# First raw-Bass version of the whole decoder layer: software-pipelined self- and cross-attention in one block, then a routed expert FFN in a second block

A Trainium2 kernel in raw Bass, reviewed for correctness before it was run.

## The reference

~~~python
import numpy as np
import jax
import jax.numpy as jnp
def _softmax(x, axis=-1):
    return jax.nn.softmax(x, axis=axis)
def _gelu(x):
    return jax.nn.gelu(x, approximate=True)
def _silu(x):
    return jax.nn.silu(x)
def _sigmoid(x):
    return jax.nn.sigmoid(x)
def _layernorm(x, axis=-1, eps=1e-05):
    m = jnp.mean(x, axis=axis, keepdims=True)
    v = jnp.var(x, axis=axis, keepdims=True)
    return (x - m) / jnp.sqrt(v + eps)
def _scatter_add(tgt, idx, src, axis=0):
    return tgt.at[idx].add(src)
def _segment_sum(src, seg, n):
    return jax.ops.segment_sum(src, seg, n)
kernel_name = 'mk_decoder_postln_d1_seqx_r8_94738b'
def setup_inputs(seed: int=0):
    np.random.seed(seed)
    _w = jnp.asarray
    def _rec_inputs():
        import jax
        import jax.numpy as jnp
        _rk = jax.random.key(seed)
        x = -0.0002928 + 1 * jax.random.normal(jax.random.fold_in(_rk, 1), (8, 256, 128), jnp.float32)
        _lenS = 256 - jax.random.randint(jax.random.fold_in(_rk, 7), (8,), 0, max(1, 256 // 4) + 1, jnp.int32)
        _lenS2 = 512 - jax.random.randint(jax.random.fold_in(_rk, 8), (8,), 0, max(1, 512 // 4) + 1, jnp.int32)
        _ctx_1024P = jax.random.normal(jax.random.fold_in(_rk, 11), (8, 16, 128), jnp.float32)
        _ctx_1024c = jax.random.dirichlet(jax.random.fold_in(_rk, 511), 0.3 * jnp.ones((16,), jnp.float32), (8, 512))
        _ctx_1024t = jnp.einsum('bsk,bkd->bsd', _ctx_1024c, _ctx_1024P)
        _ctx_1024t = _ctx_1024t * jax.lax.rsqrt(jnp.mean(jnp.square(_ctx_1024t)) + 1e-12) * 0.953939
        ctx_1024 = -1.39393e-06 + 0.999914 * (_ctx_1024t + 0.3 * jax.random.normal(jax.random.fold_in(_rk, 611), (8, 512, 128), jnp.float32))
        return (x, ctx_1024)
    x, ctx_1024 = _rec_inputs()
    def _L0_attn_setup():
        import jax, jax.numpy as jnp
        import numpy as np
        DIM = 128
        NUM_HEADS = 16
        HEAD_DIM = DIM // NUM_HEADS
        key = jax.random.key(seed)
        ks = jax.random.split(key, 9)
        s = 1.0 / np.sqrt(DIM)
        return {'x': jax.random.normal(ks[0], (2, 512, DIM), dtype=jnp.float32), 'Wq': jax.random.normal(ks[1], (DIM, DIM), dtype=jnp.float32) * s, 'bq': jnp.zeros((DIM,), dtype=jnp.float32), 'Wk': jax.random.normal(ks[2], (DIM, DIM), dtype=jnp.float32) * s, 'bk': jnp.zeros((DIM,), dtype=jnp.float32), 'Wv': jax.random.normal(ks[3], (DIM, DIM), dtype=jnp.float32) * s, 'bv': jnp.zeros((DIM,), dtype=jnp.float32), 'Wo': jax.random.normal(ks[4], (DIM, DIM), dtype=jnp.float32) * s, 'bo': jnp.zeros((DIM,), dtype=jnp.float32)}
    _L0_attn_all = _L0_attn_setup()
    _L0_attn_in = {k: v for k, v in _L0_attn_all.items() if k in ('Wq', 'bq', 'Wk', 'bk', 'Wv', 'bv', 'Wo', 'bo')}
    del _L0_attn_all
    def _L0_xattn_setup():
        import jax, jax.numpy as jnp
        import numpy as np
        from math import sqrt
        D_MODEL = 128
        N_HEADS = 16
        E = D_MODEL // N_HEADS
        key = jax.random.key(seed)
        ks = jax.random.split(key, 11)
        B, L, S = (2, 256, 256)
        s = 1.0 / sqrt(D_MODEL)
        return {'queries': jax.random.normal(ks[0], (B, L, D_MODEL), jnp.float32), 'keys': jax.random.normal(ks[1], (B, S, D_MODEL), jnp.float32), 'values': jax.random.normal(ks[2], (B, S, D_MODEL), jnp.float32), 'Wq': jax.random.normal(ks[3], (D_MODEL, D_MODEL), jnp.float32) * s, 'bq': jnp.zeros((D_MODEL,), jnp.float32), 'Wk': jax.random.normal(ks[4], (D_MODEL, D_MODEL), jnp.float32) * s, 'bk': jnp.zeros((D_MODEL,), jnp.float32), 'Wv': jax.random.normal(ks[5], (D_MODEL, D_MODEL), jnp.float32) * s, 'bv': jnp.zeros((D_MODEL,), jnp.float32), 'Wo': jax.random.normal(ks[6], (D_MODEL, D_MODEL), jnp.float32) * s, 'bo': jnp.zeros((D_MODEL,), jnp.float32)}
    _L0_xattn_all = _L0_xattn_setup()
    _L0_xattn_in = {k: v for k, v in _L0_xattn_all.items() if k in ('Wq', 'bq', 'Wk', 'bk', 'Wv', 'bv', 'Wo', 'bo')}
    del _L0_xattn_all
    def _L0_ffn_setup():
        import jax, jax.numpy as jnp
        import numpy as np
        S, B, H, I, E = (64, 2, 128, 352, 8)
        key = jax.random.key(seed)
        ks = jax.random.split(key, 5)
        return {'hidden_states': jax.random.normal(ks[0], (S, B, H), dtype=jnp.float32), 'router_w': jax.random.normal(ks[1], (E, H), dtype=jnp.float32) * 0.02, 'gate_w': jax.random.normal(ks[2], (E, I, H), dtype=jnp.float32) * 0.02, 'up_w': jax.random.normal(ks[3], (E, I, H), dtype=jnp.float32) * 0.02, 'down_w': jax.random.normal(ks[4], (E, H, I), dtype=jnp.float32) * 0.02}
    _L0_ffn_all = _L0_ffn_setup()
    _L0_ffn_in = {k: v for k, v in _L0_ffn_all.items() if k in ('router_w', 'gate_w', 'up_w', 'down_w')}
    del _L0_ffn_all
    return {'x': x, 'ctx_1024': ctx_1024, 'L0_attn_Wq': _L0_attn_in['Wq'], 'L0_attn_bq': _L0_attn_in['bq'], 'L0_attn_Wk': _L0_attn_in['Wk'], 'L0_attn_bk': _L0_attn_in['bk'], 'L0_attn_Wv': _L0_attn_in['Wv'], 'L0_attn_bv': _L0_attn_in['bv'], 'L0_attn_Wo': _L0_attn_in['Wo'], 'L0_attn_bo': _L0_attn_in['bo'], 'L0_xattn_Wq': _L0_xattn_in['Wq'], 'L0_xattn_bq': _L0_xattn_in['bq'], 'L0_xattn_Wk': _L0_xattn_in['Wk'], 'L0_xattn_bk': _L0_xattn_in['bk'], 'L0_xattn_Wv': _L0_xattn_in['Wv'], 'L0_xattn_bv': _L0_xattn_in['bv'], 'L0_xattn_Wo': _L0_xattn_in['Wo'], 'L0_xattn_bo': _L0_xattn_in['bo'], 'L0_ffn_router_w': _L0_ffn_in['router_w'], 'L0_ffn_gate_w': _L0_ffn_in['gate_w'], 'L0_ffn_up_w': _L0_ffn_in['up_w'], 'L0_ffn_down_w': _L0_ffn_in['down_w']}
def reference(x, ctx_1024, L0_attn_Wq, L0_attn_bq, L0_attn_Wk, L0_attn_bk, L0_attn_Wv, L0_attn_bv, L0_attn_Wo, L0_attn_bo, L0_xattn_Wq, L0_xattn_bq, L0_xattn_Wk, L0_xattn_bk, L0_xattn_Wv, L0_xattn_bv, L0_xattn_Wo, L0_xattn_bo, L0_ffn_router_w, L0_ffn_gate_w, L0_ffn_up_w, L0_ffn_down_w):
    import jax
    import jax.numpy as jnp
    def _L0_attn_ref(x, Wq, bq, Wk, bk, Wv, bv, Wo, bo):
        import jax, jax.numpy as jnp
        import numpy as np
        DIM = 128
        NUM_HEADS = 16
        HEAD_DIM = DIM // NUM_HEADS
        q = jnp.einsum('bsd,df->bsf', x, Wq) + bq
        k = jnp.einsum('bsd,df->bsf', x, Wk) + bk
        v = jnp.einsum('bsd,df->bsf', x, Wv) + bv
        scale = 1.0 / np.sqrt(HEAD_DIM)
        scores = jnp.einsum('bqd,bkd->bqk', q, k) * scale
        attn = jax.nn.softmax(scores, axis=-1)
        out = jnp.einsum('bqk,bkd->bqd', attn, v)
        return jnp.einsum('bsd,df->bsf', out, Wo) + bo
    def _L0_xattn_ref(queries, keys, values, Wq, bq, Wk, bk, Wv, bv, Wo, bo):
        import jax, jax.numpy as jnp
        import numpy as np
        from math import sqrt
        D_MODEL = 128
        N_HEADS = 16
        E = D_MODEL // N_HEADS
        B, L, _ = queries.shape
        S = keys.shape[1]
        H = N_HEADS
        q = (queries @ Wq + bq).reshape(B, L, H, E)
        k = (keys @ Wk + bk).reshape(B, S, H, E)
        v = (values @ Wv + bv).reshape(B, S, H, E)
        scale = 1.0 / sqrt(E)
        scores = jnp.einsum('blhe,bshe->bhls', q, k)
        A = jax.nn.softmax(scale * scores, axis=-1)
        V = jnp.einsum('bhls,bshd->blhd', A, v)
        out = V.reshape(B, L, H * E) @ Wo + bo
        return out
    def _L0_ffn_ref(hidden_states, router_w, gate_w, up_w, down_w):
        import jax, jax.numpy as jnp
        import numpy as np
        S, B, H, I, E = (64, 2, 128, 352, 8)
        router_logits = jnp.einsum('sbh,eh->sbe', hidden_states, router_w)
        routing_indices = jnp.argmax(router_logits, axis=-1)
        out = jnp.zeros_like(hidden_states)
        for e in range(E):
            mask = (routing_indices == e)[..., None]
            xe = jnp.where(mask, hidden_states, 0.0)
            g = jnp.einsum('sbh,ih->sbi', xe, gate_w[e])
            u = jnp.einsum('sbh,ih->sbi', xe, up_w[e])
            ye = jnp.einsum('sbi,hi->sbh', jax.nn.silu(g) * u, down_w[e])
            out = out + jnp.where(mask, ye, 0.0)
        return out
    x = _layernorm(x + _L0_attn_ref(x, L0_attn_Wq, L0_attn_bq, L0_attn_Wk, L0_attn_bk, L0_attn_Wv, L0_attn_bv, L0_attn_Wo, L0_attn_bo), axis=-1)
    x = _layernorm(x + _L0_xattn_ref(x, ctx_1024, ctx_1024, L0_xattn_Wq, L0_xattn_bq, L0_xattn_Wk, L0_xattn_bk, L0_xattn_Wv, L0_xattn_bv, L0_xattn_Wo, L0_xattn_bo), axis=-1)
    x = _layernorm(x + _L0_ffn_ref(x, L0_ffn_router_w, L0_ffn_gate_w, L0_ffn_up_w, L0_ffn_down_w), axis=-1)
    return x
_drawn_inputs = setup_inputs
def setup_inputs(seed=0):
    import zlib
    import numpy as np
    out = dict(_drawn_inputs(seed))
    spreads = {'L0_attn_bq': (0.0, 0.1),
     'L0_attn_bk': (0.0, 0.8),
     'L0_attn_bv': (0.0, 0.1),
     'L0_attn_bo': (0.0, 0.1),
     'L0_xattn_bq': (0.0, 0.364),
     'L0_xattn_bk': (0.0, 0.8),
     'L0_xattn_bv': (0.0, 0.1),
     'L0_xattn_bo': (0.0, 0.1)}
    factors = {'L0_ffn_router_w': 6.194,
     'L0_ffn_gate_w': 5.883,
     'L0_ffn_up_w': 5.857,
     'L0_ffn_down_w': 5.84}
    for name, (base, spread) in spreads.items():
        noise = np.random.default_rng([zlib.crc32(name.encode()), seed]).standard_normal(out[name].shape)
        drawn = base * np.exp(spread * noise) if base else spread * noise
        out[name] = jnp.asarray(drawn.astype(out[name].dtype))
    for name, factor in factors.items():
        out[name] = (out[name] * factor).astype(out[name].dtype)
    return out
~~~

## The kernel

A first version; none has passed the check yet.

The kernel runs one post-LN decoder layer for eight batches. Attention is a four-stage pipeline in which trip `i` handles self-attention for batch `i+2`, the cross projections for `i+1`, cross scores and PV for `i`, and the closing steps for `i-1`. All small matmuls share PSUM banks X and Y through `filled`/`taken` counters. Cross scores use a high/low float32r split stacked along the contraction axis, a fixed exponent shift of 30, and a ones column in V for the denominator. The second block buckets tokens by argmax expert into 23 padded tiles, runs each tile through its expert, normalises, and scatters rows to `out`.

~~~python
from contextlib import ExitStack
import concourse.bass as bass
from concourse import mybir
F32 = mybir.dt.float32
F32R = mybir.dt.float32r
I32 = mybir.dt.int32
U32 = mybir.dt.uint32
ALU = mybir.AluOpType
ACT = mybir.ActivationFunctionType
AX = mybir.AxisListType
P = 128
LN_EPS = 1e-5
H, E = 16, 8
G, J = 4, 4
SCALE = 1.0 / float(E) ** 0.5
CEILING = 30.0
CH = 16
END = ("T0", "T1", "aT", "y2", "x2T", "lg")
PROJ = ("k2", "q2", "v2", "nq", "nk")
SELF = ("qk1", "v1", "s1", "p1T", "o1", "y1", "x1T")
SLOTS = {0: (("k2", "Y"),), 1: (("q2", "X"), ("T0", "X"), ("T1", "Y")), 2: (("qk1", "X"),), 3: (("v2", "Y"), ("aT", "X")),
         4: (("v1", "Y"),), 5: (("y2", "X"),), 6: (("s1", "Y"),), 7: (("nq", "X"),), 8: (("p1T", "Y"),), 9: (("nk", "X"),),
         10: (("o1", "Y"),), 11: (("x2T", "X"), ("y1", "Y")), 12: (("lg", "X"),), 14: (("x1T", "Y"),)}
ORDER = tuple(s for n in range(CH) for s in SLOTS.get(n, ()))
BANK = dict(ORDER)
LOOP = (2, 6)
def parts(i, B):
    return (END if 1 <= i <= B else ()) + (PROJ if 0 <= i + 1 < B else ()) + (SELF if 0 <= i + 2 < B else ())
def fill_numbers(B):
    at, count = {}, {"X": 0, "Y": 0}
    for i in range(-2, B + 1):
        for step, bank in ORDER:
            if step in parts(i, B):
                count[bank] += 1
                at[step, i] = count[bank]
    return at
def attention(nc, ctx, w, io):
    B, S, D = io["x"].shape
    SC = io["ctxT"].shape[1] // B
    QT, KT = S // P, SC // P
    x_t = io["x"].rearrange("b (t p) d -> b p t d", p=P)
    at = fill_numbers(B)
    lo, hi = LOOP
    def number(step, i, back=0):
        if isinstance(i, int):
            return at[step, i - back]
        first = at[step, lo - back]
        each = at[step, lo + 1] - at[step, lo]
        return first + each * (i - lo)
    for step, _ in ORDER:
        for back in (0, 1):
            assert all(at[step, n - back] - at[step, lo - back] == (at[step, lo + 1] - at[step, lo]) * (n - lo)
                       for n in range(lo, hi))
    def sb(name, shape, dt=F32):
        return ctx.enter_context(nc.sbuf_tensor(name, shape, dt))
    def sem(name):
        return ctx.enter_context(nc.semaphore(name))
    xTb = sb("xTb", [P, S])
    xrow = sb("xrow", [P, QT, D])
    xb = sb("xb", [P, QT, D])
    qkT1 = sb("qkT1", [P, 2, S])
    v1 = sb("v1", [P, QT, D])
    negmax1 = sb("negmax1", [P, QT])
    shift1 = sb("shift1", [P, QT])
    p1 = sb("p1", [P, QT, S])
    sum1 = sb("sum1", [P, QT])
    rsum1 = sb("rsum1", [P, QT])
    p1T = sb("p1T", [P, QT, S])
    o1T = sb("o1T", [P, S])
    t1 = sb("t1", [P, QT, D])
    st1 = sb("st1", [P, QT, 6])
    mv1 = sb("mv1", [P, QT, 2])
    ve1 = sb("ve1", [P, QT])
    rstd1 = sb("rstd1", [P, QT])
    x1 = sb("x1", [P, QT, D])
    x1b = sb("x1b", [P, B, QT, D])
    x1T = sb("x1T", [P, S])
    ctxb = sb("ctxb", [P, SC])
    qsplit = sb("qsplit", [P, 2, S], F32R)
    ksplit = sb("ksplit", [P, 2, SC], F32R)
    sq = sb("sq", [P, S], F32R)
    sk = sb("sk", [P, SC], F32R)
    kst = sb("kst", [P, 2, G, SC], F32R)
    qrep = sb("qrep", [P, G, S])
    qst = sb("qst", [P, 2, G, J, S], F32R)
    vaug = sb("vaug", [P, 2, KT, H, 32])
    NP2 = 4
    p2 = sb("p2", [P, NP2, J * S])
    oS = sb("oS", [P, G, S])
    rden = sb("rden", [P, QT, H])
    att = sb("att", [P, QT, H, E])
    aT = sb("aT", [P, S])
    t2 = sb("t2", [P, QT, D])
    st2 = sb("st2", [P, QT, 6])
    mv2 = sb("mv2", [P, QT, 2])
    ve2 = sb("ve2", [P, QT])
    rstd2 = sb("rstd2", [P, QT])
    x2s = sb("x2s", [P, QT, D])
    x2T = sb("x2T", [P, S])
    half = sb("half", [P, QT])
    qd = nc.dram_tensor("q_parts", [2, P, S], F32).ap()
    kd = nc.dram_tensor("k_parts", [2, P, SC], F32).ap()
    psS = ctx.enter_context(nc.psum_tensor("psS", [P, 2, J * S], F32))
    psO = ctx.enter_context(nc.psum_tensor("psO", [P, G, S], F32))
    psX = ctx.enter_context(nc.psum_tensor("psX", [P, 512], F32))
    psY = ctx.enter_context(nc.psum_tensor("psY", [P, 512], F32))
    ps = {"X": psX, "Y": psY}
    filled = {"X": sem("X_filled"), "Y": sem("Y_filled")}
    taken = {"X": sem("X_taken"), "Y": sem("Y_taken")}
    xT_in, xrow_in, ctx_in = sem("xT_in"), sem("xrow_in"), sem("ctx_in")
    xb_ready, rstd1_ready, x1b_ready, rstd2_ready, x2_stored = (
        sem(n) for n in ("xb_ready", "rstd1_ready", "x1b_ready", "rstd2_ready", "x2_stored"))
    negmax_ready, shift_ready, rsum_ready = sem("negmax_ready"), sem("shift_ready"), sem("rsum_ready")
    t1_ready, st1_ready, mv1_ready, ve1_ready, x1_ready = (
        sem(n) for n in ("t1_ready", "st1_ready", "mv1_ready", "ve1_ready", "x1_ready"))
    t2_ready, st2_ready, mv2_ready, ve2_ready, x2_ready = (
        sem(n) for n in ("t2_ready", "st2_ready", "mv2_ready", "ve2_ready", "x2_ready"))
    qhigh_ready, khigh_ready, rden_ready = sem("qhigh_ready"), sem("khigh_ready"), sem("rden_ready")
    sq_ready, sk_ready = sem("sq_ready"), sem("sk_ready")
    heads_ready, vaug_cleared = sem("heads_ready"), sem("vaug_cleared")
    kd_in, qd_in, kst_in, qrep_in, qst_ready = (sem(n) for n in ("kd_in", "qd_in", "kst_in", "qrep_in", "qst_ready"))
    scores_done, probs_ready, pv_done, o_taken = (sem(n) for n in ("scores_done", "probs_ready", "pv_done", "o_taken"))
    block = ctx.enter_context(nc.Block())
    def rounds(eng, one):
        for i in range(-2, lo):
            one(i, i % 2, parts(i, B))
        with eng.Fori(0, (hi - lo) // 2) as r:
            for p in range(2):
                one(lo + p + 2 * r, p, parts(lo, B))
        for i in range(hi, B + 1):
            one(i, i % 2, parts(i, B))
    @block.sync
    def _(sp):
        for dst, src in w["loads"]:
            sp.dma_start(dst, src).then_inc(w["sem"], 16)
        def one(i, p, steps):
            later = not isinstance(i, int) or i > -2
            if "qk1" in steps:
                if later:
                    sp.wait_ge(filled["Y"], number("v1", i, 1))
                sp.dma_start(xTb[:], io["xT"][:, bass.ds((i + 2) * S, S)]).then_inc(xT_in, 16)
                if later:
                    sp.wait_ge(xb_ready, i + 2)
                sp.dma_start(xrow[:], x_t[bass.ds(i + 2, 1)].rearrange("b p t d -> p (b t) d")).then_inc(xrow_in, 16)
            if isinstance(i, int) and i == 0:
                sp.wait_ge(w["empty_ready"], 3)
                for dst, src in w["background"]:
                    sp.dma_start(dst, src).then_inc(w["background_in"], 16)
            if "k2" in steps:
                if not isinstance(i, int) or i > -1:
                    sp.wait_ge(filled["Y"], number("v2", i, 1))
                sp.dma_start(ctxb[:], io["ctxT"][:, bass.ds((i + 1) * SC, SC)]).then_inc(ctx_in, 16)
                q = 1 - p
                if not isinstance(i, int) or i >= 0:
                    sp.wait_ge(kst_in, 64 * (i + 1))
                    sp.wait_ge(qrep_in, 64 * (i + 1))
                sp.wait_ge(taken["Y"], number("k2", i))
                sp.dma_start(kd.rearrange("c p s -> p c s"), ksplit[:].bitcast(F32)).then_inc(kd_in, 16)
                sp.wait_ge(taken["X"], number("q2", i))
                sp.dma_start(qd.rearrange("c p s -> p c s"), qsplit[:].bitcast(F32)).then_inc(qd_in, 16)
                sp.wait_ge(kd_in, 16 * (i + 2))
                if not isinstance(i, int) or i >= 1:
                    sp.wait_ge(scores_done, CH * i)
                for c in range(4):
                    sp.dma_start(kst[32 * c:32 * c + 32, q].bitcast(F32),
                                 kd[c % 2].rearrange("(g r) s -> r g s", g=G)).then_inc(kst_in, 16)
                sp.wait_ge(qd_in, 16 * (i + 2))
                if not isinstance(i, int) or i >= 0:
                    sp.wait_ge(qst_ready, i + 1)
                for c in range(4):
                    sp.dma_start(qrep[32 * c:32 * c + 32],
                                 qd[c // 2].rearrange("(g r) s -> r g s", g=G)).then_inc(qrep_in, 16)
        rounds(sp, one)
    @block.tensor
    def _(pe):
        def mm(out_, l, r, start=True, stop=True, **k):
            return nc.tensor.matmul(out_, l, r, start=start, stop=stop, **k)
        def step(name, i, p):
            bank = ps[BANK[name]]
            fill = number(name, i)
            if not isinstance(fill, int) or fill > 1:
                pe.wait_ge(taken[BANK[name]], fill - 1)
            if name == "qk1":
                pe.wait_ge(xT_in, 16 * (i + 3))
                mm(bank[:, 0:S], w["wqk1"][:, 0], xTb[:])
                last = mm(bank[:, S:2 * S], w["wqk1"][:, 1], xTb[:])
            elif name == "v1":
                for n in range(QT):
                    last = mm(bank[:, n * D:(n + 1) * D], xTb[:, n * P:(n + 1) * P], w["wv1"][:])
            elif name == "s1":
                pe.wait_ge(taken["X"], number("qk1", i))
                for n in range(QT):
                    last = mm(bank[:, n * S:(n + 1) * S], qkT1[:, 0, n * P:(n + 1) * P], qkT1[:, 1, :])
            elif name == "p1T":
                for kt in range(QT):
                    for n in range(QT):
                        last = nc.tensor.transpose(bank[:, kt * S + n * P:kt * S + (n + 1) * P],
                                                   p1[:, n, kt * P:(kt + 1) * P], w["ident"])
            elif name == "o1":
                for kt in range(QT):
                    last = mm(bank[:, 0:S], v1[:, kt, :], p1T[:, kt, :], start=kt == 0, stop=kt == QT - 1)
            elif name == "y1":
                for n in range(QT):
                    last = mm(bank[:, n * D:(n + 1) * D], o1T[:, n * P:(n + 1) * P], w["wo1"][:])
            elif name == "x1T":
                pe.wait_ge(x1_ready, i + 3)
                for n in range(QT):
                    last = nc.tensor.transpose(bank[:, n * P:(n + 1) * P], x1[:, n, :], w["ident"])
            elif name == "q2":
                pe.wait_ge(taken["Y"], number("x1T", i, 1))
                last = mm(bank[:, 0:S], w["wq2"][:], x1T[:])
            elif name == "k2":
                pe.wait_ge(ctx_in, 16 * (i + 2))
                last = mm(bank[:], w["wk2"][:], ctxb[:])
            elif name == "v2":
                for n in range(KT):
                    last = mm(bank[:, n * D:(n + 1) * D], ctxb[:, n * P:(n + 1) * P], w["wv2"][:])
            elif name == "nq":
                pe.wait_ge(sq_ready, i + 2)
                last = mm(bank[:, 0:S], w["heads"][:], sq[:])
            elif name == "nk":
                pe.wait_ge(sk_ready, i + 2)
                last = mm(bank[:], w["heads"][:], sk[:])
            elif name in ("T0", "T1"):
                n = int(name == "T1")
                pe.wait_ge(o_taken, 2 * i)
                for g in range(G):
                    last = nc.tensor.transpose(bank[:, g * P:(g + 1) * P], oS[:, g, n * P:(n + 1) * P], w["ident"])
            elif name == "aT":
                pe.wait_ge(taken["Y"], number("T1", i))
                for n in range(QT):
                    last = nc.tensor.transpose(bank[:, n * P:(n + 1) * P], att[:, n].rearrange("p h e -> p (h e)"), w["ident"])
            elif name == "y2":
                pe.wait_ge(taken["X"], number("aT", i))
                for n in range(QT):
                    last = mm(bank[:, n * D:(n + 1) * D], aT[:, n * P:(n + 1) * P], w["wo2"][:])
            elif name == "x2T":
                pe.wait_ge(x2_ready, i)
                for n in range(QT):
                    last = nc.tensor.transpose(bank[:, n * P:(n + 1) * P], x2s[:, n, :], w["ident"])
            else:
                pe.wait_ge(taken["X"], number("x2T", i))
                for n in range(QT):
                    last = mm(bank[:, 8 * n:8 * n + 8], x2T[:, n * P:(n + 1) * P], w["router"][:])
            last.then_inc(filled[BANK[name]], 1)
        def scores(i, p, c):
            g, kt = c // KT, c % KT
            if c == 0:
                pe.wait_ge(kst_in, 64 * (i + 1))
                pe.wait_ge(qst_ready, i + 1)
            if c >= 2 or not isinstance(i, int) or i > 0:
                pe.wait_ge(probs_ready, CH * i + c - 1)
            for jj in range(J // 2):
                last = mm(psS[:, c % 2, jj * 2 * S:(jj + 1) * 2 * S], kst[:, p, g, kt * P:(kt + 1) * P],
                          qst[:, p, g, 2 * jj:2 * jj + 2, :])
            last.then_inc(scores_done, 1)
        def times_v(i, p, c):
            g, kt = c // KT, c % KT
            if c % 8 == 0 and (not isinstance(i, int) or i > 0):
                pe.wait_ge(o_taken, 2 * i - 1 + c // 8)
            pe.wait_ge(probs_ready, CH * i + c + 1)
            for j in range(J):
                last = mm(psO[32 * j:32 * j + 32, g, :], vaug[:, p, kt, G * g + j, :], p2[:, c % NP2, j * S:(j + 1) * S],
                          start=kt == 0, stop=kt == KT - 1, tile_position=(0, 32 * j), skip_group_check=True)
            last.then_inc(pv_done, 1)
        def one(i, p, steps):
            cross = not isinstance(i, int) or 0 <= i < B
            for c in range(CH):
                if cross and c + 1 < CH:
                    scores(i, p, c + 1)
                if cross and c == CH - 1 and "k2" in steps:
                    scores(i + 1, 1 - p, 0)
                for name, _ in SLOTS.get(c, ()):
                    if name in steps:
                        step(name, i, p)
                if cross:
                    times_v(i, p, c)
            if isinstance(i, int) and i == -1:
                scores(0, 0, 0)
        pe.wait_ge(w["sem"], w["n"])
        pe.wait_ge(heads_ready, 1)
        pe.wait_ge(vaug_cleared, 2)
        rounds(pe, one)
    @block.scalar
    def _(act):
        def one(i, p, steps):
            cross = not isinstance(i, int) or 0 <= i < B
            for c in range(CH):
                if cross:
                    act.wait_ge(scores_done, CH * i + c + 1)
                    if c >= NP2 or not isinstance(i, int) or i > 0:
                        act.wait_ge(pv_done, CH * i + c + 1 - NP2)
                    nc.scalar.activation(p2[:, c % NP2, :], psS[:, c % 2, :], ACT.Exp, scale=SCALE,
                                         bias=-CEILING).then_inc(probs_ready, 1)
                if c == 3 and "qk1" in steps:
                    act.wait_ge(filled["X"], number("qk1", i))
                    nc.scalar.activation(qkT1[:, 0, :], psX[:, 0:S], ACT.Identity, bias=w["bcol"][:, 0:1])
                    nc.scalar.activation(qkT1[:, 1, :], psX[:, S:2 * S], ACT.Identity,
                                         bias=w["bcol"][:, 1:2]).then_inc(taken["X"], 1)
                if c == 7 and "s1" in steps:
                    act.wait_ge(shift_ready, i + 3)
                    for n in range(QT):
                        last = nc.scalar.activation(p1[:, n, :], psY[:, n * S:(n + 1) * S], ACT.Exp, scale=SCALE,
                                                    bias=shift1[:, n:n + 1], accum_out=sum1[:, n:n + 1])
                    last.then_inc(taken["Y"], 1)
        act.wait_ge(w["sem"], w["n"])
        rounds(act, one)
    @block.vector
    def _(dve):
        V = nc.vector
        def read(name, i):
            dve.wait_ge(filled[BANK[name]], number(name, i))
            return ps[BANK[name]]
        def took(name, ins):
            ins.then_inc(taken[BANK[name]], 1)
        def split(name, i, dst, n, bias, high_ready):
            bank = read(name, i)
            V.tensor_scalar(dst[:, 0, :], bank[:, 0:n], bias, None, ALU.add).then_inc(high_ready, 1)
            dve.wait_ge(high_ready, i + 2)
            took(name, V.scalar_tensor_tensor(dst[:, 1, :], bank[:, 0:n], bias, dst[:, 0, :].bitcast(F32),
                                              ALU.add, ALU.subtract))
        def statistics(src, src_ready, st, st_ready, mv, mv_ready, ve, ve_ready, count):
            dve.wait_ge(src_ready, count)
            for n in range(QT):
                last = V.bn_stats(st[:, n, :], src[:, n, :])
            last.then_inc(st_ready, 1)
            dve.wait_ge(st_ready, count)
            for n in range(QT):
                last = V.bn_aggr(mv[:, n, :], st[:, n, :])
            last.then_inc(mv_ready, 1)
            dve.wait_ge(mv_ready, count)
            V.tensor_scalar(ve[:], mv[:, :, 1], LN_EPS, None, ALU.add).then_inc(ve_ready, 1)
        def outputs(half, count):
            dve.wait_ge(pv_done, count)
            V.tensor_copy(oS[:, 2 * half:2 * half + 2], psO[:, 2 * half:2 * half + 2]).then_inc(o_taken, 1)
        def step(name, i, p):
            if name == "k2":
                if not isinstance(i, int) or i >= 0:
                    dve.wait_ge(kd_in, 16 * (i + 1))
                    dve.wait_ge(sk_ready, i + 1)
                split("k2", i, ksplit, SC, w["bcol"][:, 3:4], khigh_ready)
            elif name == "q2":
                if not isinstance(i, int) or i >= 0:
                    dve.wait_ge(qd_in, 16 * (i + 1))
                    dve.wait_ge(sq_ready, i + 1)
                split("q2", i, qsplit, S, w["bcol"][:, 2:3], qhigh_ready)
            elif name in ("T0", "T1"):
                n = int(name == "T1")
                T = read(name, i)[:].rearrange("p (h c) -> p h c", c=32)
                V.reciprocal(rden[:, n, :], T[:, :, E]).then_inc(rden_ready, 1)
                dve.wait_ge(rden_ready, 2 * i - 1 + n)
                took(name, V.tensor_tensor(att[:, n], T[:, :, 0:E], rden[:, n, :].unsqueeze(2).broadcast_to([P, H, E]), ALU.mult))
            elif name == "v2":
                if not isinstance(i, int) or i > 0:
                    dve.wait_ge(pv_done, CH * i)
                bank = read(name, i)
                took(name, V.tensor_tensor(vaug[:, 1 - p, :, :, 0:E], bank[:].rearrange("p (t h e) -> p t h e", t=KT, h=H),
                                           w["bv2"][:].rearrange("p (h e) -> p h e", h=H).unsqueeze(1).broadcast_to([P, KT, H, E]),
                                           ALU.add))
            elif name == "aT":
                took(name, V.tensor_copy(aT[:], read(name, i)[:, 0:S]))
            elif name == "v1":
                took(name, V.tensor_tensor(v1[:], read(name, i)[:, 0:QT * D].rearrange("p (t d) -> p t d", t=QT),
                                           w["bv1"][:].unsqueeze(1).broadcast_to([P, QT, D]), ALU.add))
            elif name == "y2":
                bank = read(name, i)
                dve.wait_ge(x1b_ready, i)
                V.tensor_tensor(t2[:], bank[:, 0:QT * D].rearrange("p (t d) -> p t d", t=QT), x1b_of(i - 1), ALU.add).then_inc(t2_ready, 1)
                dve.wait_ge(t2_ready, i)
                dve.sem_inc(taken[BANK[name]], 1)
                statistics(t2, t2_ready, st2, st2_ready, mv2, mv2_ready, ve2, ve2_ready, i)
            elif name == "s1":
                bank = read(name, i)
                V.tensor_reduce(negmax1[:], bank[:].rearrange("p (t k) -> p t k", t=QT), AX.X, ALU.max,
                                negate=True).then_inc(negmax_ready, 1)
                dve.wait_ge(negmax_ready, i + 3)
                V.tensor_scalar(shift1[:], negmax1[:], SCALE, None, ALU.mult).then_inc(shift_ready, 1)
            elif name == "nq":
                took(name, V.tensor_reduce(w["qnorm"][:, bass.ds(i + 1, 1)], read(name, i)[:, 0:S], AX.X, ALU.max))
            elif name == "nk":
                took(name, V.tensor_reduce(w["knorm"][:, bass.ds(i + 1, 1)], read(name, i)[:], AX.X, ALU.max))
            elif name == "p1T":
                bank = read(name, i)
                V.reciprocal(rsum1[:], sum1[:]).then_inc(rsum_ready, 1)
                took(name, V.tensor_copy(p1T[:].rearrange("p t d -> p (t d)"), bank[:]))
            elif name == "o1":
                took(name, V.tensor_copy(o1T[:], read(name, i)[:, 0:S]))
            elif name == "x2T":
                took(name, V.tensor_copy(x2T[:], read(name, i)[:, 0:S]))
            elif name == "y1":
                bank = read(name, i)
                dve.wait_ge(xb_ready, i + 3)
                dve.wait_ge(rsum_ready, i + 3)
                for n in range(QT):
                    last = V.scalar_tensor_tensor(t1[:, n, :], bank[:, n * D:(n + 1) * D], rsum1[:, n:n + 1], xb[:, n, :],
                                                  ALU.mult, ALU.add)
                last.then_inc(t1_ready, 1)
                dve.wait_ge(t1_ready, i + 3)
                dve.sem_inc(taken[BANK[name]], 1)
                statistics(t1, t1_ready, st1, st1_ready, mv1, mv1_ready, ve1, ve1_ready, i + 3)
            elif name == "lg":
                took(name, V.tensor_copy(w["logits"][:, bass.ds(QT * (i - 1), QT), :],
                                         read(name, i)[:, 0:8 * QT].rearrange("p (t e) -> p t e", t=QT)))
            elif name == "x1T":
                dve.wait_ge(rstd1_ready, i + 3)
                if not isinstance(i, int) or i > -2:
                    dve.wait_ge(x1b_ready, i + 2)
                for n in range(QT):
                    last = V.tensor_scalar(x1[:, n, :], t1[:, n, :], mv1[:, n, 0:1], rstd1[:, n:n + 1], ALU.subtract, ALU.mult)
                last.then_inc(x1_ready, 1)
                took(name, V.tensor_copy(x1T[:], read(name, i)[:, 0:S]))
        def x1b_of(b):
            return x1b[:, bass.ds(b, 1)].rearrange("p b t d -> p (b t) d")
        def one(i, p, steps):
            cross = not isinstance(i, int) or 0 <= i < B
            if not isinstance(i, int) or i >= 1:
                outputs(1, CH * i)
            for c in range(CH):
                for name, _ in SLOTS.get(c, ()):
                    if name in steps and name != "qk1":
                        step(name, i, p)
                if c == 6 and "y2" in steps:
                    dve.wait_ge(rstd2_ready, i)
                    if not isinstance(i, int) or i >= 2:
                        dve.wait_ge(x2_stored, i - 1)
                    for n in range(QT):
                        last = V.tensor_scalar(x2s[:, n, :], t2[:, n, :], mv2[:, n, 0:1], rstd2[:, n:n + 1], ALU.subtract, ALU.mult)
                    last.then_inc(x2_ready, 1)
                if c == 9 and cross:
                    outputs(0, CH * i + 8)
        dve.wait_ge(w["sem"], w["n"])
        V.tensor_copy(w["heads"][:], w["same_head"]).then_inc(heads_ready, 1)
        rounds(dve, one)
    @block.gpsimd
    def _(pool):
        Q = nc.gpsimd
        def one(i, p, steps):
            if "qk1" in steps:
                pool.wait_ge(xrow_in, 16 * (i + 3))
                if not isinstance(i, int) or i > -2:
                    pool.wait_ge(t1_ready, i + 2)
                Q.tensor_tensor(xb[:], xrow[:], w["bo1"][:].unsqueeze(1).broadcast_to([P, QT, D]), ALU.add).then_inc(xb_ready, 1)
            if "k2" in steps:
                if not isinstance(i, int) or i >= 0:
                    pool.wait_ge(filled["X"], number("nk", i, 1))
                pool.wait_ge(khigh_ready, i + 2)
                Q.tensor_tensor(sk[:], ksplit[:, 0, :].bitcast(F32), ksplit[:, 0, :].bitcast(F32), ALU.mult).then_inc(sk_ready, 1)
                pool.wait_ge(qhigh_ready, i + 2)
                Q.tensor_tensor(sq[:], qsplit[:, 0, :].bitcast(F32), qsplit[:, 0, :].bitcast(F32), ALU.mult).then_inc(sq_ready, 1)
            if "y2" in steps:
                pool.wait_ge(ve2_ready, i)
                Q.tensor_tensor(rstd2[:], ve2[:], half[:], ALU.pow).then_inc(rstd2_ready, 1)
            if "k2" in steps:
                pool.wait_ge(qrep_in, 64 * (i + 2))
                if not isinstance(i, int) or i >= 1:
                    pool.wait_ge(scores_done, CH * i)
                for j in range(J):
                    last = Q.tensor_scalar(qst[:, 1 - p, :, j, :], qrep[:], w["place"][:, j:j + 1], 1.0, ALU.mult, ALU.mult)
                last.then_inc(qst_ready, 1)
            if "y2" in steps:
                pool.wait_ge(x2_ready, i)
                Q.tensor_copy(w["x2"][:, bass.ds(QT * (i - 1), QT), 0:D], x2s[:]).then_inc(x2_stored, 1)
            if "qk1" in steps:
                pool.wait_ge(ve1_ready, i + 3)
                Q.tensor_tensor(rstd1[:], ve1[:], half[:], ALU.pow).then_inc(rstd1_ready, 1)
                pool.wait_ge(x1_ready, i + 3)
                Q.tensor_tensor(x1b_of(i + 2), x1[:], w["bo2"][:].unsqueeze(1).broadcast_to([P, QT, D]), ALU.add).then_inc(x1b_ready, 1)
        def x1b_of(b):
            return x1b[:, bass.ds(b, 1)].rearrange("p b t d -> p (b t) d")
        Q.memset(vaug[:, :, :, :, E:32], 0.0).then_inc(vaug_cleared, 1)
        pool.wait_ge(vaug_cleared, 1)
        Q.memset(vaug[:, :, :, :, E:E + 1], 1.0).then_inc(vaug_cleared, 1)
        Q.memset(half[:], -0.5)
        Q.memset(w["empty"][:, 0:D], 0.0).then_inc(w["empty_ready"], 1)
        Q.memset(w["empty"][:, D:D + 4].bitcast(I32), B * S).then_inc(w["empty_ready"], 1)
        Q.iota(w["x2"][:, :, D:D + 4].bitcast(I32), [[P, B * QT], [0, 4]], base=0, channel_multiplier=1).then_inc(w["empty_ready"], 1)
        pool.wait_ge(w["sem"], w["n"])
        rounds(pool, one)
        pool.wait_ge(x2_stored, B)
def experts(nc, ctx, w, io):
    out = io["out"].rearrange("b s d -> (b s) d")
    NTOK, D = out.shape
    NT, NE, F = NTOK // P, w["logits"].shape[2], w["gu"].shape[2] // 2
    NS = w["slots"].shape[0] // P
    FC = w["down"].shape[2]
    tail = F - (FC - 1) * P
    def sb(name, shape, dt=F32):
        return ctx.enter_context(nc.sbuf_tensor(name, shape, dt))
    def sem(name):
        return ctx.enter_context(nc.semaphore(name))
    top = sb("top", [P, NT])
    is_top = sb("is_top", [P, NT, NE])
    rank = sb("rank", [P, NT, NE])
    first = sb("first", [P, NT])
    chosen = sb("chosen", [P, NT, NE])
    total = sb("total", [P, NE, NT])
    upto = sb("upto", [P, NE, NT])
    before = sb("before", [P, NE, NT])
    over = sb("over", [P, NE, NT])
    tiles = sb("tiles", [P, NE])
    ends = sb("ends", [P, NE])
    base = sb("base", [P, NE])
    local = sb("local", [P, NT, NE])
    place = sb("slot_all", [P, NT, NE])
    mine = sb("slot_mine", [P, NT, NE])
    slot_f = sb("slot_f", [P, NT])
    slot = sb("slot", [P, NT], U32)
    past = sb("past", [P, NS, NE])
    expert_f = sb("expert_f", [P, NS])
    expert = sb("expert", [P, NS], I32)
    xs = sb("xs", [P, 2, D + 4])
    xsT = sb("xsT", [P, 2, P])
    silu = sb("silu", [P, 2, F])
    hid = sb("hid", [P, 2, FC * P])
    hidT = sb("hidT", [P, 2, FC, P])
    t3 = sb("t3", [P, 2, D])
    st3 = sb("st3", [P, 2, 6])
    mv3 = sb("mv3", [P, 2, 2])
    ve3 = sb("ve3", [P, 2])
    rstd3 = sb("rstd3", [P, 2])
    y3 = sb("y3", [P, 2, D])
    half3 = sb("half3", [P, 1])
    psX = ctx.enter_context(nc.psum_tensor("psXs", [P, 512], F32))
    psG = ctx.enter_context(nc.psum_tensor("psG", [P, 2, 512], F32))
    psU = ctx.enter_context(nc.psum_tensor("psU", [P, 2, 512], F32))
    psH = ctx.enter_context(nc.psum_tensor("psH", [P, 512], F32))
    psY = ctx.enter_context(nc.psum_tensor("psYs", [P, 2, 512], F32))
    routed, chosen_ready, counted = sem("routed"), sem("chosen_ready"), sem("counted")
    slot_ready, expert_ready, scattered = sem("slot_ready"), sem("expert_ready"), sem("scattered")
    xs_in = [sem("even_tile_in"), sem("odd_tile_in")]
    xT_done, xT_taken, gu_done, silu_ready = (sem(n) for n in ("xs_turned", "xsT_ready", "gu_done", "silu_ready"))
    hid_ready, hT_done, hT_taken, y_done, t3_ready = (sem(n) for n in ("hid_ready", "hid_turned", "hidT_ready", "y_done", "t3_ready"))
    st3_ready, mv3_ready, ve3_ready, rstd3_ready, y3_ready = (
        sem(n) for n in ("st3_ready", "mv3_ready", "ve3_ready", "rstd3_ready", "y3_ready"))
    stored = [sem("even_stored"), sem("odd_stored")]
    hid_cleared, half_set = sem("hid_cleared"), sem("half_set")
    c = w["route_consts"]
    block = ctx.enter_context(nc.Block())
    tile_rows = w["slots"].rearrange("(s p) c -> s p c", p=P)
    def pairs(eng, one, n, lead):
        loops = (n - lead - 2) // 2
        for s in range(lead):
            one(s, s % 2, s // 2)
        with eng.Fori(0, loops) as r:
            for k in range(2):
                one(lead + k + 2 * r, k, lead // 2 + r)
        for s in range(lead + 2 * loops, n):
            one(s, s % 2, s // 2)
    def at_least(eng, s, low, sem_, count):
        if not isinstance(s, int) or s >= low:
            eng.wait_ge(sem_, count)
    @block.vector
    def _(dve):
        V = nc.vector
        steps = [0]
        def link(ins):
            steps[0] += 1
            ins.then_inc(routed, 1)
            dve.wait_ge(routed, steps[0])
        def by_expert(a):
            return a.unsqueeze(1).broadcast_to([P, NT, NE])
        V.memset(hid[:], 0.0).then_inc(hid_cleared, 1)
        link(V.tensor_reduce(top[:], w["logits"][:], AX.X, ALU.max))
        link(V.tensor_tensor(is_top[:], w["logits"][:], top[:].unsqueeze(2).broadcast_to([P, NT, NE]), ALU.is_equal))
        link(V.tensor_tensor(rank[:], is_top[:], by_expert(c["rank"]), ALU.mult))
        link(V.tensor_reduce(first[:], rank[:], AX.X, ALU.max))
        V.tensor_tensor(chosen[:], rank[:], first[:].unsqueeze(2).broadcast_to([P, NT, NE]), ALU.is_equal).then_inc(chosen_ready, 1)
        dve.wait_ge(counted, 1)
        link(V.tensor_copy(total[:], psU[:, 0, 0:NT * NE].rearrange("p (t e) -> p e t", t=NT)))
        flat = lambda a: a.rearrange("p e t -> p (e t)")
        link(V.tensor_tensor_scan(flat(upto[:]), c["within"], flat(total[:]), 0.0, ALU.mult, ALU.add))
        link(V.tensor_tensor(before[:], upto[:], total[:], ALU.subtract))
        link(V.tensor_tensor(over[:], upto[:, :, NT - 1:NT].broadcast_to([P, NE, NT]),
                             c["steps"].unsqueeze(1).broadcast_to([P, NE, NT]), ALU.is_gt))
        link(V.tensor_reduce(tiles[:], over[:], AX.X, ALU.add))
        link(V.tensor_tensor_scan(ends[:], c["ones8"], tiles[:], 0.0, ALU.mult, ALU.add))
        link(V.tensor_tensor(base[:], ends[:], tiles[:], ALU.subtract))
        link(V.tensor_tensor(local[:], psG[:, 0, 0:NT * NE].rearrange("p (t e) -> p t e", t=NT),
                             before[:].rearrange("p e t -> p t e"), ALU.add))
        link(V.scalar_tensor_tensor(place[:], by_expert(base[:]), float(P), local[:], ALU.mult, ALU.add))
        link(V.tensor_tensor(mine[:], place[:], chosen[:], ALU.mult))
        link(V.tensor_reduce(slot_f[:], mine[:], AX.X, ALU.add))
        V.tensor_copy(slot[:], slot_f[:]).then_inc(slot_ready, 1)
        link(V.tensor_tensor(past[:], ends[:].unsqueeze(1).broadcast_to([P, NS, NE]),
                             c["tile"].unsqueeze(2).broadcast_to([P, NS, NE]), ALU.is_le))
        link(V.tensor_reduce(expert_f[:], past[:], AX.X, ALU.add))
        V.tensor_scalar(expert[:], expert_f[:], float(NE - 1), None, ALU.min).then_inc(expert_ready, 1)
        def one(s, p, h):
            dve.wait_ge(silu_ready, s + 1)
            at_least(dve, s, 2, hT_done, s - 1)
            V.tensor_tensor(hid[:, p, 0:F], silu[:, p, :], psU[:, p, 0:F], ALU.mult).then_inc(hid_ready, 1)
            if not isinstance(s, int) or s >= 1:
                finish(s - 1, 1 - p, h - 1 + p)
        def finish(s, p, h):
            dve.wait_ge(y_done, s + 1)
            V.tensor_tensor(t3[:, p], psY[:, p, 0:D], xs[:, p, 0:D], ALU.add).then_inc(t3_ready, 1)
            dve.wait_ge(t3_ready, s + 1)
            V.bn_stats(st3[:, p], t3[:, p]).then_inc(st3_ready, 1)
            dve.wait_ge(st3_ready, s + 1)
            V.bn_aggr(mv3[:, p], st3[:, p]).then_inc(mv3_ready, 1)
            dve.wait_ge(mv3_ready, s + 1)
            V.tensor_scalar(ve3[:, p:p + 1], mv3[:, p, 1:2], LN_EPS, None, ALU.add).then_inc(ve3_ready, 1)
            dve.wait_ge(rstd3_ready, s + 1)
            at_least(dve, s, 2, stored[p], 16 * h)
            V.tensor_scalar(y3[:, p], t3[:, p], mv3[:, p, 0:1], rstd3[:, p:p + 1], ALU.subtract, ALU.mult).then_inc(y3_ready, 1)
        pairs(dve, one, NS, 2)
        finish(NS - 1, (NS - 1) % 2, (NS - 1) // 2)
    @block.tensor
    def _(pe):
        def mm(out_, l, r, start=True, stop=True):
            return nc.tensor.matmul(out_, l, r, start=start, stop=stop)
        pe.wait_ge(chosen_ready, 1)
        one_hot = chosen[:].rearrange("p t e -> p (t e)")
        mm(psG[:, 0, 0:NT * NE], c["earlier"], one_hot)
        mm(psU[:, 0, 0:NT * NE], c["ones"], one_hot).then_inc(counted, 1)
        pe.wait_ge(expert_ready, 1)
        pe.wait_ge(w["background_in"], 16 * len(w["background"]))
        def turn(s, p, h):
            pe.wait_ge(xs_in[p], 16 * (h + 1))
            at_least(pe, s, 1, xT_taken, s)
            nc.tensor.transpose(psX[:, 0:P], xs[:, p, 0:D], w["ident"]).then_inc(xT_done, 1)
        def down(s, p, e):
            for n in range(FC):
                k = P if n < FC - 1 else tail
                last = mm(psY[:, p, 0:D], hidT[0:k, p, n, :], w["down"][0:k, bass.ds(e, 1), n, :].rearrange("k e n -> k (e n)"),
                          start=n == 0, stop=n == FC - 1)
            last.then_inc(y_done, 1)
        def one(s, p, h):
            e = pe.value_load(expert[0:1, bass.ds(s, 1)], min_val=0, max_val=NE - 1)
            pe.wait_ge(xT_taken, s + 1)
            at_least(pe, s, 2, hid_ready, s - 1)
            for n, bank in ((0, psG), (1, psU)):
                last = mm(bank[:, p, 0:F], xsT[:, p, :], w["gu"][:, bass.ds(e, 1), n * F:(n + 1) * F].rearrange("k e n -> k (e n)"))
            last.then_inc(gu_done, 1)
            if not isinstance(s, int) or s + 1 < NS:
                turn(s + 1, 1 - p, h + p)
            pe.wait_ge(hid_ready, s + 1)
            at_least(pe, s, 1, hT_taken, s)
            if isinstance(s, int) and s == 0:
                pe.wait_ge(hid_cleared, 1)
            for n in range(FC):
                last = nc.tensor.transpose(psH[:, n * P:(n + 1) * P], hid[:, p, n * P:(n + 1) * P], w["ident"])
            last.then_inc(hT_done, 1)
            pe.wait_ge(hT_taken, s + 1)
            at_least(pe, s, 2, t3_ready, s - 1)
            down(s, p, e)
        turn(0, 0, 0)
        pairs(pe, one, NS, 2)
    @block.scalar
    def _(act):
        def one(s, p, h):
            act.wait_ge(xT_done, s + 1)
            at_least(act, s, 2, gu_done, s - 1)
            nc.scalar.activation(xsT[:, p, :], psX[:, 0:P], ACT.Identity).then_inc(xT_taken, 1)
            act.wait_ge(gu_done, s + 1)
            at_least(act, s, 2, hid_ready, s - 1)
            nc.scalar.activation(silu[:, p, :], psG[:, p, 0:F], ACT.Silu).then_inc(silu_ready, 1)
            act.wait_ge(hT_done, s + 1)
            at_least(act, s, 2, y_done, s - 1)
            nc.scalar.activation(hidT[:, p].rearrange("p n t -> p (n t)"), psH[:, 0:FC * P], ACT.Identity).then_inc(hT_taken, 1)
        pairs(act, one, NS, 2)
    @block.sync
    def _(sp):
        def one(s, p, h):
            at_least(sp, s, 2, stored[p], 16 * h)
            sp.dma_start(xs[:, p], tile_rows[bass.ds(s, 1)].rearrange("s p c -> p (s c)")).then_inc(xs_in[p], 16)
        sp.wait_ge(scattered, 16 * NT)
        pairs(sp, one, NS, 2)
    @block.gpsimd
    def _(pool):
        nc.gpsimd.memset(half3[:], -0.5).then_inc(half_set, 1)
        pool.wait_ge(half_set, 1)
        pool.wait_ge(slot_ready, 1)
        pool.wait_ge(w["background_in"], 16 * len(w["background"]))
        for t in range(NT):
            nc.gpsimd.indirect_dma_start(out=w["slots"], out_offset=bass.IndirectOffsetOnAxis(ap=slot[:, t:t + 1], axis=0),
                                         in_=w["x2"][:, t, :], in_offset=None).then_inc(scattered, 16)
        def one(s, p, h):
            pool.wait_ge(ve3_ready, s + 1)
            nc.gpsimd.tensor_tensor(rstd3[:, p:p + 1], ve3[:, p:p + 1], half3[:], ALU.pow).then_inc(rstd3_ready, 1)
            pool.wait_ge(y3_ready, s + 1)
            nc.gpsimd.indirect_dma_start(out=out, out_offset=bass.IndirectOffsetOnAxis(ap=xs[:, p, D:D + 1].bitcast(U32), axis=0),
                                         in_=y3[:, p, :], in_offset=None, bounds_check=NTOK - 1,
                                         oob_is_err=False).then_inc(stored[p], 16)
        pairs(pool, one, NS, 2)
        for p in range(2):
            pool.wait_ge(stored[p], 16 * ((NS + 1 - p) // 2))
def decoder_layer(nc, x, xT, ctxT, Wq1, bq1, Wk1, bk1, Wv1, bv1, Wo1, bo1, Wq2, bq2, Wk2, bk2, Wv2, bv2, Wo2, bo2,
                  routerT, gate_up, down, shape_consts, out):
    B, S, D = x.shape
    NT = B * S // P
    NE, F = down.shape[0], down.shape[1]
    NS = NT + NE - 1
    io = {"x": x, "xT": xT, "ctxT": ctxT, "out": out}
    with ExitStack() as whole:
        def sb(name, shape, dt=F32):
            return whole.enter_context(nc.sbuf_tensor(name, shape, dt))
        w = {"wqk1": sb("wqk1", [P, 2, D]), "bcol": sb("bcol", [P, 4]), "heads": sb("heads", [P, P], F32R),
             "shape_consts": sb("shape_consts_sb", [P, shape_consts.shape[1]]), "router": sb("router", [P, NE])}
        for n in ("wv1", "wo1", "wq2", "wk2", "wv2", "wo2", "bv1", "bv2", "bo1", "bo2"):
            w[n] = sb(n + "_sb", [P, D])
        cs = w["shape_consts"]
        at = [0]
        def const(n):
            at[0] += n
            return cs[:, at[0] - n:at[0]]
        w["ident"], w["same_head"], w["place"] = const(P), const(P), const(J)
        w["route_consts"] = {"earlier": const(P), "ones": const(P), "within": const(NE * NT), "rank": const(NE),
                             "ones8": const(NE), "steps": const(NT), "tile": const(NS)}
        assert at[0] == shape_consts.shape[1]
        w["qnorm"], w["knorm"] = sb("qnorm", [P, B]), sb("knorm", [P, B])
        w["logits"] = sb("logits", [P, NT, NE])
        w["x2"] = sb("x2", [P, NT, D + 4])
        w["empty"] = sb("empty", [P, D + 4])
        w["gu"] = sb("gu", [P, NE, 2 * F])
        w["down"] = sb("down_sb", [P, NE, -(-F // P), D])
        w["slots"] = nc.dram_tensor("slots", [NS * P, D + 4], F32).ap()
        loads = [(w["wqk1"][:, 0], Wq1), (w["wqk1"][:, 1], Wk1), (cs[:], shape_consts)]
        loads += [(w["bcol"][:, n:n + 1], b.rearrange("(p a) -> p a", a=1)) for n, b in enumerate((bq1, bk1, bq2, bk2))]
        loads += [(w[n][:], a) for n, a in (("wv1", Wv1), ("wo1", Wo1), ("wq2", Wq2), ("wk2", Wk2), ("wv2", Wv2), ("wo2", Wo2))]
        loads += [(w[n][:], b.rearrange("(a p) -> a p", a=1).broadcast_to([P, D]))
                  for n, b in (("bv1", bv1), ("bv2", bv2), ("bo1", bo1), ("bo2", bo2))]
        loads += [(w["router"][:], routerT)]
        w["loads"], w["n"] = loads, 16 * len(loads)
        whole_tiles = F // P * P
        w["background"] = [(w["gu"][:], gate_up)]
        w["background"] += [(w["down"][:, :, n, :], down[:, n * P:(n + 1) * P, :].rearrange("e k n -> k e n")) for n in range(F // P)]
        w["background"] += [(w["down"][0:F - whole_tiles, :, F // P, :], down[:, whole_tiles:, :].rearrange("e k n -> k e n")),
                            (w["slots"].rearrange("(s p) c -> p s c", p=P), w["empty"][:].unsqueeze(1).broadcast_to([P, NS, D + 4]))]
        w["sem"] = whole.enter_context(nc.semaphore("weights_in"))
        w["background_in"] = whole.enter_context(nc.semaphore("background_in"))
        w["empty_ready"] = whole.enter_context(nc.semaphore("empty_ready"))
        with ExitStack() as ctx:
            attention(nc, ctx, w, io)
        with ExitStack() as ctx:
            experts(nc, ctx, w, io)
def _laid_out(x, ctx_1024, **inputs):
    import numpy as np
    plain = np.ascontiguousarray
    B, S, D = x.shape
    NE, F, _ = inputs["L0_ffn_gate_w"].shape
    NT = B * S // P
    out = {"x": plain(x), "xT": plain(x.reshape(B * S, D).T), "ctxT": plain(ctx_1024.reshape(-1, D).T)}
    for layer, tag in (("attn", "1"), ("xattn", "2")):
        for n in ("q", "k", "v", "o"):
            out["W" + n + tag] = plain(inputs[f"L0_{layer}_W{n}"])
            out["b" + n + tag] = plain(inputs[f"L0_{layer}_b{n}"])
    out["routerT"] = plain(inputs["L0_ffn_router_w"].T)
    gate_up = np.concatenate([inputs["L0_ffn_gate_w"], inputs["L0_ffn_up_w"]], axis=1)
    out["gate_up"] = plain(gate_up.transpose(2, 0, 1))
    out["down"] = plain(inputs["L0_ffn_down_w"].transpose(0, 2, 1))
    p = np.arange(P)
    parts_ = [
        np.eye(P),
        p[:, None] // E == p[None, :] // E,
        p[:, None] % 32 // E == np.arange(J)[None, :],
        p[:, None] < p[None, :],
        np.ones((P, P)),
        np.tile(np.arange(NE * NT) % NT != 0, (P, 1)),
        np.tile(np.arange(NE, 0, -1), (P, 1)),
        np.ones((P, NE)),
        np.tile(np.arange(NT) * P, (P, 1)),
        np.tile(np.arange(NT + NE - 1), (P, 1)),
    ]
    out["shape_consts"] = np.concatenate([a.astype(np.float32) for a in parts_], axis=1)
    return out
def kernel(**inputs):
    import numpy as np
    import concourse.bacc as bacc
    from concourse.bass_utils import run_bass_kernel_spmd
    nc = bacc.Bacc("TRN2", target_bir_lowering=False, num_devices=1)
    arrays = _laid_out(**{k: np.asarray(v) for k, v in inputs.items()})
    args = {n: nc.dram_tensor(n, a.shape, mybir.dt.from_np(a.dtype), kind="ExternalInput").ap() for n, a in arrays.items()}
    shape = inputs["x"].shape
    out = nc.dram_tensor("out", shape, F32, kind="ExternalOutput").ap()
    decoder_layer(nc, out=out, **args)
    r = run_bass_kernel_spmd(nc, [arrays], core_ids=[0])
    return r.results[0]["out"]
~~~

## The check

The check is the build for the chip, then a run in the instruction-level simulator with its race detector on. The run must end, and the outputs must be finite and agree with the reference within bounds. The ways it can end:

A. it passes
B. a data race: two accesses to the same memory (SBUF, PSUM or DRAM) that nothing orders, a PSUM bank conflict among them
C. a semaphore race: a wait that different increments can meet, or an increment or clear that is not ordered with a wait and can change what the wait sees
D. deadlock or hang: instructions wait on each other for ever, whether the build finds the cycle, the simulator stops, or the run times out
E. NaN or inf turns up in an output or on the way
F. wrong values: finite, but they differ from the reference by more than the check allows
G. a read of memory that was never written or still holds another tile's data, or an access out of bounds
H. the build refuses the kernel: no space, an operand or instruction that the hardware rules do not allow, or a check of the builder such as low-precision accumulation
I. the chip stops the program with an error

## The review, before the run

**Space.** SBUF use is about 53 KB for the whole kernel plus 126 KB for attention per partition, below the usable 208 KB. PSUM in attention is psS 4 + psO 2 + X 1 + Y 1 = 8 banks. In experts it is 1+2+2+1+2 = 8.

**X/Y bank counters.** A full trip makes 9 X fills and 9 Y fills. Trips 1 to 5 are all full, so the linear `number()` holds, and the assertion checks it. Every fill has exactly one taker: ACT for `qk1` and `s1`, DVE for the rest, with `sem_inc` after `t1_ready`/`t2_ready`. ACT and DVE both raise `taken`, but each taker waits for a fill that itself waited for the previous take. The increments are therefore totally ordered.

**psS and p2.** `scores` waits `CH * i + c - 1`, which is the exp of chunk c-2. ACT waits `pv_done` at c+1-4 for the p2 ring of four. Both counts are right across trips.

**psO and oS.** `c % 8 == 0` waits `o_taken` at 2i-1 or 2i, which matches bank 0 or bank 1 of batch i-1. DVE reads one bank while PE writes the other. The later `start` in a bank clears only written-bits, and the four `j` outputs lie in different quadrants. This agrees with the Trainium skill, "PSUM — Partial Sum Buffer". `oS` is overwritten only after DVE has seen T1 filled.

**vaug.** v2 waits `pv_done >= CH*i`. Trip 7 is the tight case: `times_v(7, 0)` runs before any later Y fill. In trip 6, PE `y2` waits for aT's take, which follows v2 in DVE order, so the read is covered.

**DMA semaphores.** `kst_in` and `qrep_in` take four DMAs per trip, with waits only at multiples of 64. SP waits for the earlier 64 before issuing more. `kd` and `qd` are rewritten only after those reads finish. `xT_in`, `xrow_in` and `ctx_in` have one DMA in flight each. `weights_in`, `background_in` and `scattered` are waited at their totals.

**Same-engine reads.** DVE waits on its own semaphore before each dependent read. Pool's `half` memset has no semaphore. However, Pool's later `xb` feeds `xb_ready`, then DVE y1, then `ve1_ready`, on which Pool waits before `pow`. That closes the chain.

**Deadlock.** ACT handles `s1` after exp(7); its scores are issued at PE c=6, before `s1`. Pool's `qst` waits for q2/k2 of this trip and the previous trip's scores, and where y2 runs it also stands behind the wait on `ve2_ready` in Pool's queue. In experts, `turn(s+1)` needs tile s-1 stored. That follows from `finish(s-1)`, which needs nothing of PE later than gu(s), issued earlier. No cycle found.

**Experts.** `pairs` covers 0–1, 2–19 and 20–22. The h values passed to `finish` and `turn` are s//2. The final waits are 12 and 11 stores. The tile bound is 16+8-1 = 23. Padding rows hold id 2048 and are dropped by `bounds_check=NTOK - 1`. `hid` columns 352–383 are cleared, and the tail matmul uses 96 rows.

**Layouts and numerics.** kst rows are hi, lo, hi, lo and qrep rows hi, hi, lo, lo, which gives all four products. `place` keeps head 4g+j. Cross logits have a spread near 1.4, so exp(s-30) stays normal in fp32 and cancels in the ratio. Precision is near fp32, so argmax flips are unlikely. `qnorm`/`knorm` are written and never used.

**Uninitialised reads.** kst, qrep, vaug, x2 and slots are fully written before use. The unwritten `down` rows 96–127 are never read.

**Least trust.** The operand rules around float32r come first: `kst` is written by DMA through `.bitcast(F32)` and then read as float32r by matmul. The bitcast does avoid the HWDGE cast ban in the Trainium skill, "DMA: Bandwidth & Descriptors". Next are the float `bias=-CEILING`, the 3-D moving operand `qst[:, p, g, 2 * jj:2 * jj + 2, :]` against a 2-D output, and the unordered scatters into `slots`. Those scatters are safe by distinct addresses, unless footprints are taken conservatively.

Chances: A 59, B 7, C 4, D 4, E 1, F 6, G 2, H 16, I 1.

Forecast: A.

## The result

The version passed the check.

## Why

No earlier try and no run with a part left out is shown. The pass confirms the whole; the reasons below come from the code.

**Banks X and Y.** A full trip fills each bank nine times, and trips 1 to 5 are full, so the loop over trips 2 to 5 can use linear counts. The host assertion in `attention` checks that. Each fill after a bank's first waits `pe.wait_ge(taken[BANK[name]], fill - 1)`, so ACT and DVE can share one counter without their increments overtaking each other. A step that skipped its take would stop PE at the next fill; a second take could let PE write a bank still being read.

**s1 in bank Y.** DVE and ACT both read this fill. DVE's `tensor_reduce` raises `negmax_ready`, DVE waits for it and writes `shift1`, and ACT reads only after `act.wait_ge(shift_ready, i + 3)`. Had ACT waited on `filled["Y"]` instead, it could have read `shift1` too early and read the bank beside DVE.

**Score and probability buffers.** `pe.wait_ge(probs_ready, CH * i + c - 1)` means the exp of chunk c-2, the last user of that half of `psS`. ACT's `CH * i + c + 1 - NP2` means PV of chunk c-4, which used that slot of the four in `p2`.

**psO and oS.** `o_taken` is 2i-1 once half 0 of batch i-1 is copied and 2i after half 1. PE waits for 2i-1 at c = 0 and 2i at c = 8. Groups 0 and 1 lie in one bank and 2 and 3 in the other, so DVE and PE use different banks.

**vaug.** Apart from the start-up wait on `vaug_cleared`, no semaphore of its own hands v2's write to PE. In trip 6, v2 is followed by aT in DVE order, and PE's y2 waits for aT's take. Later steps of that trip, nq among them, also wait for DVE takes that follow v2, so `times_v(7, 0)` is well covered.

**DMA counts.** `kst_in` and `qrep_in` rise by 64 a trip. SP waits for `64 * (i + 1)` before reusing the scratch in DRAM, so batches cannot mix in one count. A reader waiting for 16 or 48 could have been satisfied by different mixes of the four transfers' increments.

**Layout.** Row blocks of `kst` are high, low, high, low; those of `qrep` are high, high, low, low. The contraction therefore holds all four products, and `place` keeps one head. Using `c % 2` on both sides would have dropped the cross terms and counted the others twice.

**Experts.** `pairs` covers tiles 0–1, 2–19 and 20–22. Sixteen token tiles over eight experts need at most 16 + 8 - 1 = 23 padded tiles. Padding rows keep id 2048 and are dropped by `bounds_check=NTOK - 1`. `slots` is filled before the scatters, by the wait on `background_in`, and read only after `scattered` reaches its total.

**Numerics.** The fixed shift of 30 cancels in the ratio only while the exponentials neither overflow nor vanish. `qnorm` and `knorm` are computed, but no printed line uses them as a guard.

**Not settled.** The error margin, inputs with much larger cross logits, and which waits could be removed are not run. The handover between the two blocks reuses SBUF and PSUM. The code shows only `pool.wait_ge(x2_stored, B)` and the end of the first block there, so the pass is consistent with the block end ordering the engines but does not isolate it.

## On a chip

The Trainium skill, "ScalarE: Activation LUTs", reports `exp` measured up to 165 ULP off; no chip run is shown, so error on a chip, including any near-tie flipped in the routing argmax, is not settled. That a real indirect DMA drops the padding rows rests only on `bounds_check=NTOK - 1, oob_is_err=False` in the code; no chip run is shown.

## The review in hindsight

The forecast was right. What decided it was turning the shared counters into numbers: nine fills per bank in a full trip, c-2 for `psS`, c-4 for `p2`, 2i-1 and 2i for `o_taken`. It also looked for the trip where the usual cover is missing, trip 7 for `vaug`, and found another wait that closes it.

Three places were thinner than the verdict suggests. "Every fill has exactly one taker" is true, but one taker is not one reader: s1 is read by DVE and then ACT in the same bank, and the wait on `shift_ready` that separates them was not examined. The handover between the two blocks, where memory is reused, was not mentioned. "Cross logits have a spread near 1.4" was stated without its working, though the fixed shift depends on it.

The 16 for H was caution about float32r operands, the float bias and the 3-D moving operand; the build accepted them.

## What to carry to other kernels

When several engines share one PSUM bank through a fill counter and a take counter, list every reader of each fill, not only the one that signals, and find the wait that separates the readers. The Trainium skill, "PSUM — Partial Sum Buffer", says that even two reads by different engines collide when they touch the same bank and quadrant at the same time. In a software pipeline, recount the first and last trips by hand, where steps fall away and a buffer may lose the wait that usually covers it. Where several DMAs share a semaphore, wait only for the full total of a batch, and do not start the next batch before that total is reached.
